# Moving the last three V-projection units into the first attention group's idle output slots, with earlier weight loads, an earlier output-bank switch and per-tile layernorm statistics in the last group

A Trainium2 kernel in raw Bass, reviewed for correctness before it was run.

## The reference

~~~python
import numpy as np
import jax
import jax.numpy as jnp
def _softmax(x, axis=-1):
    return jax.nn.softmax(x, axis=axis)
def _gelu(x):
    return jax.nn.gelu(x, approximate=True)
def _silu(x):
    return jax.nn.silu(x)
def _sigmoid(x):
    return jax.nn.sigmoid(x)
def _layernorm(x, axis=-1, eps=1e-05):
    m = jnp.mean(x, axis=axis, keepdims=True)
    v = jnp.var(x, axis=axis, keepdims=True)
    return (x - m) / jnp.sqrt(v + eps)
def _scatter_add(tgt, idx, src, axis=0):
    return tgt.at[idx].add(src)
def _segment_sum(src, seg, n):
    return jax.ops.segment_sum(src, seg, n)
kernel_name = 'mk_seq_preln_d1_jaxref_r8_ad7ada'
def setup_inputs(seed: int=0):
    np.random.seed(seed)
    _w = jnp.asarray
    def _L0_attn_setup():
        import jax, jax.numpy as jnp
        import numpy as np
        HIDDEN = 512
        NH = 32
        NKV = 8
        HD = 128
        GS = 128
        BASE = 10000.0
        B, S = (2, 256)
        def _dequant(codes, scales):
            w = codes.astype(jnp.float32) - 8.0
            return w * jnp.repeat(scales, GS, axis=0)
        def _rope(x):
            s, d = (x.shape[2], x.shape[3])
            pos = jnp.arange(s, dtype=jnp.float32)
            inv_freq = 1.0 / BASE ** (jnp.arange(0, d, 2, dtype=jnp.float32) / d)
            f = pos[:, None] * inv_freq[None, :]
            cos = jnp.cos(f)[None, None]
            sin = jnp.sin(f)[None, None]
            xe = x[..., ::2]
            xo = x[..., 1::2]
            re = xe * cos - xo * sin
            ro = xo * cos + xe * sin
            return jnp.stack([re, ro], axis=-1).reshape(x.shape)
        key = jax.random.key(seed)
        ks = jax.random.split(key, 9)
        def codes(k, i, o):
            return jax.random.randint(k, (i, o), 0, 16, dtype=jnp.int32)
        def scales(k, i, o):
            return jax.random.uniform(k, (i // GS, o), dtype=jnp.float32) * 0.02
        return {'hidden_states': jax.random.normal(ks[0], (B, S, HIDDEN), jnp.float32), 'q_codes': codes(ks[1], HIDDEN, NH * HD), 'q_scales': scales(ks[2], HIDDEN, NH * HD), 'k_codes': codes(ks[3], HIDDEN, NKV * HD), 'k_scales': scales(ks[4], HIDDEN, NKV * HD), 'v_codes': codes(ks[5], HIDDEN, NKV * HD), 'v_scales': scales(ks[6], HIDDEN, NKV * HD), 'o_codes': codes(ks[7], NH * HD, HIDDEN), 'o_scales': scales(ks[8], NH * HD, HIDDEN)}
    _L0_attn_in = _L0_attn_setup()
    def _L0_ffn_setup():
        import jax, jax.numpy as jnp
        import numpy as np
        HD, M = (512, 1792)
        key = jax.random.key(seed)
        k_x, k_g, k_u, k_d = jax.random.split(key, 4)
        scale = 1.0 / np.sqrt(HD)
        x = jax.random.normal(k_x, (4, 256, HD), dtype=jnp.float16)
        W_gate = jax.random.normal(k_g, (M, HD), dtype=jnp.float16) * jnp.float16(scale)
        W_up = jax.random.normal(k_u, (M, HD), dtype=jnp.float16) * jnp.float16(scale)
        W_down = jax.random.normal(k_d, (HD, M), dtype=jnp.float16) * jnp.float16(1.0 / np.sqrt(M))
        return {'x': x, 'W_gate': W_gate, 'W_up': W_up, 'W_down': W_down}
    _L0_ffn_in = _L0_ffn_setup()
    _d = {'L0_attn_hidden_states': _L0_attn_in['hidden_states'], 'L0_attn_q_codes': _L0_attn_in['q_codes'], 'L0_attn_q_scales': _L0_attn_in['q_scales'], 'L0_attn_k_codes': _L0_attn_in['k_codes'], 'L0_attn_k_scales': _L0_attn_in['k_scales'], 'L0_attn_v_codes': _L0_attn_in['v_codes'], 'L0_attn_v_scales': _L0_attn_in['v_scales'], 'L0_attn_o_codes': _L0_attn_in['o_codes'], 'L0_attn_o_scales': _L0_attn_in['o_scales'], 'L0_ffn_W_gate': _L0_ffn_in['W_gate'], 'L0_ffn_W_up': _L0_ffn_in['W_up'], 'L0_ffn_W_down': _L0_ffn_in['W_down']}
    _x0 = _d['L0_attn_hidden_states']
    _d['L0_attn_hidden_states'] = jax.random.normal(jax.random.fold_in(jax.random.key(seed), 1), (4, 256, 512), dtype=_x0.dtype)
    del _x0
    return _d
def reference(L0_attn_hidden_states, L0_attn_q_codes, L0_attn_q_scales, L0_attn_k_codes, L0_attn_k_scales, L0_attn_v_codes, L0_attn_v_scales, L0_attn_o_codes, L0_attn_o_scales, L0_ffn_W_gate, L0_ffn_W_up, L0_ffn_W_down):
    def _L0_attn_ref(hidden_states, q_codes, q_scales, k_codes, k_scales, v_codes, v_scales, o_codes, o_scales):
        import jax, jax.numpy as jnp
        import numpy as np
        HIDDEN = 512
        NH = 32
        NKV = 8
        HD = 128
        GS = 128
        BASE = 10000.0
        B, S = (2, 256)
        def _dequant(codes, scales):
            w = codes.astype(jnp.float32) - 8.0
            return w * jnp.repeat(scales, GS, axis=0)
        def _rope(x):
            s, d = (x.shape[2], x.shape[3])
            pos = jnp.arange(s, dtype=jnp.float32)
            inv_freq = 1.0 / BASE ** (jnp.arange(0, d, 2, dtype=jnp.float32) / d)
            f = pos[:, None] * inv_freq[None, :]
            cos = jnp.cos(f)[None, None]
            sin = jnp.sin(f)[None, None]
            xe = x[..., ::2]
            xo = x[..., 1::2]
            re = xe * cos - xo * sin
            ro = xo * cos + xe * sin
            return jnp.stack([re, ro], axis=-1).reshape(x.shape)
        b, s, _ = hidden_states.shape
        q = hidden_states @ _dequant(q_codes, q_scales)
        k = hidden_states @ _dequant(k_codes, k_scales)
        v = hidden_states @ _dequant(v_codes, v_scales)
        q = q.reshape(b, s, NH, HD).transpose(0, 2, 1, 3)
        k = k.reshape(b, s, NKV, HD).transpose(0, 2, 1, 3)
        v = v.reshape(b, s, NKV, HD).transpose(0, 2, 1, 3)
        q = _rope(q)
        k = _rope(k)
        rf = NH // NKV
        k = jnp.repeat(k, rf, axis=1)
        v = jnp.repeat(v, rf, axis=1)
        scale = HD ** (-0.5)
        causal = jnp.tril(jnp.ones((s, s), dtype=bool))
        mask = jnp.where(causal, 0.0, -jnp.inf).astype(q.dtype)
        scores = jnp.einsum('bhqd,bhkd->bhqk', q, k) * scale + mask[None, None]
        attn = jax.nn.softmax(scores, axis=-1)
        out = jnp.einsum('bhqk,bhkd->bhqd', attn, v)
        out = out.transpose(0, 2, 1, 3).reshape(b, s, NH * HD)
        return out @ _dequant(o_codes, o_scales)
    def _L0_ffn_ref(x, W_gate, W_up, W_down):
        import jax, jax.numpy as jnp
        import numpy as np
        HD, M = (512, 1792)
        gate = jnp.einsum('bsh,mh->bsm', x, W_gate)
        up = jnp.einsum('bsh,mh->bsm', x, W_up)
        h = jax.nn.silu(gate) * up
        out = jnp.einsum('bsm,hm->bsh', h, W_down)
        return out
    x = L0_attn_hidden_states
    x = x + _L0_attn_ref(_layernorm(x, axis=-1), L0_attn_q_codes, L0_attn_q_scales, L0_attn_k_codes, L0_attn_k_scales, L0_attn_v_codes, L0_attn_v_scales, L0_attn_o_codes, L0_attn_o_scales)
    x = x + _L0_ffn_ref(_layernorm(x, axis=-1), L0_ffn_W_gate, L0_ffn_W_up, L0_ffn_W_down)
    return x
_drawn_inputs = setup_inputs
def setup_inputs(seed=0):
    import zlib
    import numpy as np
    out = dict(_drawn_inputs(seed))
    spreads = {}
    factors = {}
    for name, (base, spread) in spreads.items():
        noise = np.random.default_rng([zlib.crc32(name.encode()), seed]).standard_normal(out[name].shape)
        drawn = base * np.exp(spread * noise) if base else spread * noise
        out[name] = jnp.asarray(drawn.astype(out[name].dtype))
    for name, factor in factors.items():
        out[name] = (out[name] * factor).astype(out[name].dtype)
    return out
~~~

## The kernel before

This version passed the check below.

Parts that the change does not touch are left out, as marked.

~~~python
from contextlib import ExitStack
import concourse.bass as bass
from concourse import mybir
F32 = mybir.dt.float32
F32R = mybir.dt.float32r
F16 = mybir.dt.float16
I32 = mybir.dt.int32
ALU = mybir.AluOpType
ACT = mybir.ActivationFunctionType
P = 128
BATCH, SEQ, HID = 4, 256, 512
TOK = BATCH * SEQ
TT = TOK // P
KT = HID // P
NH, NKV = 32, 8
HPG = NH // NKV
FFN = 1792
MT = FFN // P
LATE_LN = 4
GU_AHEAD = 4
MH = MT // 2
HALF = 512
NHALF = TOK // HALF
STEPS = 2 * BATCH
EX = 2
UNITS = 1 + HPG
TRI = P + SEQ
SCALE = P ** -0.5
EPS = 1e-5
OFFSET = -8.0
MASKED = -3.0e38
def f(ap):
    return ap.bitcast(F32)
def layer_kernel(nc, x, qc, qs, kc, ks, es, vc, vs, oc, os_, wg, wu, wd, rope_cos, rope_sin, causal, eye, out):
    v_hi_d = nc.dram_tensor("v_hi_scratch", (NKV, TT, P, P), F32, kind="Internal").ap()
    v_lo_d = nc.dram_tensor("v_lo_scratch", (NKV, TT, P, P), F32, kind="Internal").ap()
    with ExitStack() as whole:
        def sem(name):
            return whole.enter_context(nc.semaphore(name))
        def sb(name, shape, dt, ctx=whole):
            return ctx.enter_context(nc.sbuf_tensor(name, shape, dt))
        def bank(name):
            return whole.enter_context(nc.psum_tensor(name, [P, HALF], F32))
# ... lines 44 to 89 left out
        def after_tile(g, s, j, i):
            return 4 * STEPS * g + (4 * s + 2 * j + i + 1)
        def after_step(g, s):
            return STEPS * g + (s + 1)
        def after_unit(g, half, w):
            return 2 * UNITS * g + (UNITS * half + w + 1)
        def after_weight(g, w):
            return UNITS * g + (w + 1)
        def after_out(g, b, i):
            return TT * g + (2 * b + i + 1)
        def out_bank(s, last):
            return ps_unit[0] if last and 4 <= s <= STEPS else ps_po
        def issued(s, first, last):
            if s < 0:
                return {-1: [(0, 1, 0)], -2: [] if first else [(0, 0, 3), (0, 0, 4)]}[s]
            if s < 3:
                return {0: [(0, 1, 1)], 1: [(0, 1, 2)], 2: [(0, 1, 3), (0, 1, 4)]}[s]
            return [] if last or s >= STEPS else {3: [(1, 0, 0)], 4: [(1, 0, 1)], 5: [(1, 0, 2)], 6: [(1, 0, 3), (1, 0, 4)],
                                                  7: [(1, 1, 0)]}[s]
        def late(s, first, last):
# ... lines 110 to 131 left out
        rows_2 = [rot[0][:], rot[1][:], tot[0][:], tot[1][:]]
        banks_1 = ps_t + ps_s
        banks_2 = [ps_unit, ps_t + [ps_po, ps_unit[2]]]
        TP = TT // 2
        def tiles(part):
            return range(TP * part, TP * part + TP)
        def stats_dve(dve, n, part):
            def aggregate(t):
                dve.wait_ge(ln_bn, TT * n + t + 1)
                dve.bn_aggr(mv[:, t, :], bn[:, t, :]).then_inc(ln_mv, 1)
            for t in tiles(part):
                if n == 0:
                    dve.wait_ge(d_x[t], 16)
                dve.bn_stats(bn[:, t, :], acc[:, t, :]).then_inc(ln_bn, 1)
                if t > TP * part:
                    aggregate(t - 1)
            aggregate(TP * part + TP - 1)
            dve.wait_ge(ln_mv, TT * n + TP * part + TP)
            dve.tensor_scalar(ln[:, 0, TP * part:TP * part + TP], mv[:, TP * part:TP * part + TP, 1], EPS, None,
                              ALU.add).then_inc(ln_var, 1)
        def sqrt_act(act, n, part):
            act.wait_ge(ln_var, 2 * n + part + 1)
            own = slice(TP * part, TP * part + TP)
            act.activation(ln[:, 1, own], ln[:, 0, own], ACT.Sqrt).then_inc(ln_sqrt, 1)
        def rstd_dve(dve, n, part):
            v, root, y, a, b, c = (ln[:, i, TP * part:TP * part + TP] for i in range(6))
            k = 5 * (2 * n + part)
            dve.wait_ge(ln_sqrt, 2 * n + part + 1)
# ... lines 160 to 216 left out
        def gate_up(pe, n):
            half = slice(n // MT * HALF, (n // MT + 1) * HALF)
            for a, banks in enumerate((ps_gate, ps_up)):
                pe.wait_ge(f_wcast, 2 * n + a + 1)
                if n % MT == 0:
                    pe.wait_ge(ln_lo, TT + TP * (n // MT + 1))
                if n >= 2:
                    pe.wait_ge(f_h, n - 1)
                for k in range(KT):
                    for part in (xn_hi, xn_lo):
                        mm = pe.matmul(banks[n % 2][:], gu_w[n % 2][:, a, k, :], part[:, k, half],
                                       start=(k == 0 and part is xn_hi), stop=(k == KT - 1 and part is xn_lo))
                mm.then_inc(f_gu, 1)
        attn_scope = whole.enter_context(ExitStack())
        def sba(name, shape, dt):
# ... lines 232 to 261 left out
        rows_1 = [prob_rows + [rot[0][:], rot[1][:]],
                  prob_rows + [k_codes[:].bitcast(F32).rearrange("p k d -> p (k d)"), k_scale_row]]
        def vw_cols(k):
            return slice(k * HALF, (k + 1) * HALF)
        cols = [slice(0, P), slice(P, TRI)]
# ... lines 267 to 272 left out
                return k_hi[:, half, :], k_lo[:, half, :]
            return q_hi[:, w - 1, half, :], q_lo[:, w - 1, half, :]
        def twice(table):
            return table[:].rearrange("p (a s) -> p a s", a=1).broadcast_to([P, 2, SEQ])
        def two(ap):
            return ap.rearrange("p (a s) -> p a s", a=2)
        def slot(half, w):
            return (UNITS * half + w) % 2
        with nc.Block() as block:
            @block.sync
            def _(sp):
                def load_x(part):
                    for t in tiles(part):
                        sp.dma_start(acc[:, t, :], x[t]).then_inc(d_x[t], 16)
                def load_e(g):
                    sp.dma_start(e_next[:].rearrange("p w k -> p (w k)"),
                                 es[bass.ds(g, 1)].rearrange("g p n -> (g p) n")).then_inc(d_es, 16)
                def load_kq(g):
                    sp.dma_start(k_codes[:], kc[bass.ds(g, 1)].rearrange("g p k d -> (g p) k d")).then_inc(d_kw, 16)
                    sp.dma_start(k_scale[:, EX:].rearrange("p k d -> p (k d)"),
# ... lines 293 to 315 left out
                load_vw(0)
                sp.wait_ge(w_lo, UNITS)
                load_vw(1)
                sp.wait_ge(vw_lo, KT)
                load_oc(0)
                load_os(0)
                for n in range(2 * TT):
                    c, t = n // TT, n % TT
                    if n == TT:
                        for i in range(4):
                            sp.wait_ge(d_vout[i], 32 * 2)
                        for b in range(BATCH):
                            load_v(0, b)
                    sp.wait_ge(v_lo, n + 1)
                    for src, dst in ((v_out_hi, v_hi_d), (v_out_lo, v_lo_d)):
                        sp.dma_start(dst[4 * c:4 * c + 4, t].rearrange("g p d -> p g d"),
                                     f(src[n % 4]).rearrange("p (g d) -> p g d", g=4)).then_inc(d_vout[n % 4], 16)
                load_kq(1)
                sp.wait_ge(e_copy, 1)
                load_e(1)
                for i in range(4):
                    sp.wait_ge(d_vout[i], 32 * 4)
                def body(g, first, last):
                    if not first and not last:
                        sp.wait_ge(w_lo, after_weight(g, UNITS - 1))
                        load_kq(g + 1)
                        sp.wait_ge(e_copy, g + 1)
                        load_e(g + 1)
                    if not last:
                        sp.wait_ge(o_prod, HPG * g + HPG)
                        load_oc(g + 1)
                    if not first:
                        sp.wait_ge(pv_mm, after_step(g, 0) - 1)
                        load_v(g, BATCH - 1)
                    if not last:
# ... lines 351 to 353 left out
                        for b in range(BATCH - 1):
                            sp.wait_ge(pv_mm, after_step(g, 2 * b + 1))
                            load_v(g + 1, b)
                groups(sp, body)
                sp.wait_ge(w_lo, after_weight(NKV - 1, UNITS - 1))
                for a in range(2):
                    sp.dma_start(gate_16[a].rearrange("p m k c -> p (m k c)"), wg[a]).then_inc(d_gu, 16)
# ... lines 361 to 365 left out
            def _(act):
                def copy(out, in_):
                    return act.activation(out, in_, ACT.Copy)
                def unit_base(g, half, w):
                    act.wait_ge(u_mm, after_unit(g, half, w))
                    if earlier(g) or half or w >= 2:
                        act.wait_ge(u_swap, 2 * (after_unit(g, half, w) - 2))
                        act.wait_ge(u_cos, after_unit(g, half, w) - 2)
                    copy(tot[slot(half, w)][:], ps_unit[0][:]).then_inc(u_base, 1)
                def unit_swap(g, half, w):
                    n = slot(half, w)
                    act.wait_ge(u_acc, EX * after_unit(g, half, w))
                    if earlier(g) or half or w >= 2:
                        act.wait_ge(u_lo, after_unit(g, half, w) - 2)
                    copy(rot[n][0:64, :], tot[n][64:128, :]).then_inc(u_swap, 1)
                    copy(rot[n][64:128, :], tot[n][0:64, :]).then_inc(u_swap, 1)
                def unit_hi(g, half, w):
                    hi, _ = u_bufs(half, w)
                    act.wait_ge(u_rot, after_unit(g, half, w))
                    if earlier(g):
                        act.wait_ge(s_mm, after_head(g - 1, 4 * half + 3, 1))
                    elif half and w:
                        act.wait_ge(d_vout[w - 1], 32 * 4)
                    copy(hi, rot[slot(half, w)][:]).then_inc(u_hi, 1)
                def weight_hi(g, w):
                    codes, prod, hi, _ = w_bufs(w)
                    act.wait_ge(d_kw if w == 0 else d_qw, 32 * (g + 1))
                    if earlier(g):
                        act.wait_ge(u_mm, after_unit(g - 1, 1, w))
                    act.activation(hi[:, 0:EX], codes[:, 0:EX], ACT.Copy, bias=OFFSET).then_inc(w_hi, 1)
                    act.wait_ge(w_prod, after_weight(g, w))
                    copy(hi[:, EX:], prod[:, EX:]).then_inc(w_hi, 1)
                def out_weights_hi(heads):
                    for h in heads:
                        copy(wo_hi[:, h, :], o_scale[:, h, :]).then_inc(o_hi, 1)
                def v_weights_hi(c, k):
                    act.wait_ge(vw_prod, KT * c + k + 1)
                    copy(vw_hi_sb[c][:, vw_cols(k)], vw_prods[c][:, vw_cols(k)]).then_inc(vw_hi, 1)
                sqrt_act(act, 0, 0)
                xn_hi_act(act, 0, 0, banks_1)
                for w in range(3):
                    weight_hi(0, w)
# ... lines 408 to 415 left out
                unit_swap(0, 0, 1)
                weight_hi(0, 4)
                unit_hi(0, 0, 0)
                unit_base(0, 0, 2)
                unit_swap(0, 0, 2)
                unit_hi(0, 0, 1)
                for n in range(2 * TT):
                    act.wait_ge(v_mm, n + 1)
                    if n >= 4:
                        act.wait_ge(d_vout[n % 4], 32 * (n // 4))
                    copy(v_out_hi[n % 4], ps_s[n % 2][:]).then_inc(v_hi, 1)
                    if n < 2:
                        unit_base(0, 0, n + 3)
                        unit_swap(0, 0, n + 3)
                        unit_hi(0, 0, n + 2)
                    if n == 2:
                        unit_hi(0, 0, UNITS - 1)
                    if 3 <= n < 3 + KT:
                        v_weights_hi(1, n - 3)
                unit_base(0, 1, 0)
                def body(g, first, last):
                    for s in range(STEPS + (3 if last else 0)):
                        if (not first or s >= 2) and s - 2 < STEPS:
                            act.wait_ge(pv_mm, after_step(g, s - 2))
                            if not first or s >= 6:
                                act.wait_ge(o_mm, after_out(g, (s - 2) // 2 - 2, 1))
                            copy(at_hi[:, ((s - 2) // 2) % 2, 2 * (s % 2):2 * (s % 2) + 2, :], two(ps_po[:])).then_inc(pv_hi, 1)
                        if last and s == STEPS:
                            sqrt_act(act, 1, 0)
# ... lines 445 to 448 left out
                        if (not first or s >= 1) and s - 1 < STEPS:
                            for j in range(2):
                                act.wait_ge(t_mm, after_head(g, s - 1, j))
                                if not first or s >= 2:
                                    act.wait_ge(pv_mm, after_step(g, s - 2))
                                copy(pt_hi[:, j, :], ps_t[j][:, 0:TRI]).then_inc(t_hi, 1)
                        if s < STEPS:
                            for j in range(2):
# ... lines 457 to 459 left out
                                    c = 2 * j + i
                                    act.activation(p, p, ACT.Exp, bias=nmax[:, s % 2, c:c + 1], scale=SCALE,
                                                   accum_out=rsum[:, s % 2, c:c + 1]).then_inc(s_exp, 1)
                                if j == 0:
                                    for dg, half, w in mid(s, first, last):
                                        unit_base(g + dg, half, w)
                        if s == 2:
                            act.wait_ge(o_prod, HPG * g + HPG)
                            if not first:
                                act.wait_ge(o_mm, after_out(g - 1, BATCH - 1, 1))
                            out_weights_hi((0, 1))
                        for dg, half, w in mid(s - 1, first, last) + late(s, first, last):
                            unit_hi(g + dg, half, w)
                        for dg, half, w in mid(s, first, last):
                            unit_swap(g + dg, half, w)
                        for dg, half, w in issued(s, first, last)[-1:]:
                            unit_base(g + dg, half, w)
# ... lines 477 to 484 left out
            def _(dve):
                def lo_part(out, full, hi):
                    return dve.tensor_tensor(out, full, f(hi), ALU.subtract)
                def product(codes, scale):
                    return dve.scalar_tensor_tensor(out=scale, in0=codes, scalar=OFFSET, in1=scale, op0=ALU.add, op1=ALU.mult)
                def weight_prod(g, w):
                    codes, scale, _, _ = w_bufs(w)
                    dve.wait_ge(d_kw if w == 0 else d_qw, 32 * (g + 1))
                    product(codes[:, EX:], scale[:, EX:]).then_inc(w_prod, 1)
                def out_prod(g, h):
                    dve.wait_ge(d_oc, 16 * (g + 1))
                    dve.wait_ge(d_os, 16 * (g + 1))
                    product(o_codes[:, h, :], o_scale[:, h, :]).then_inc(o_prod, 1)
                def next_scales(g):
                    dve.wait_ge(d_es, 16 * (g + 1))
                    if earlier(g):
                        dve.wait_ge(u_acc, EX * after_unit(g - 1, 1, UNITS - 1))
                    dve.tensor_copy(e_scale[:], e_next[:]).then_inc(e_copy, 1)
                def out_weights_lo(g, h):
                    dve.wait_ge(o_hi, HPG * g + h + 1)
                    lo_part(wo_lo[:, h, :], o_scale[:, h, :], wo_hi[:, h, :]).then_inc(o_lo_v, 1)
                def unit_gather(g, half, w):
                    n, done = slot(half, w), EX * (after_unit(g, half, w) - 1)
                    if half == 0 and w == 0:
                        dve.wait_ge(e_copy, g + 1)
                    dve.wait_ge(u_base, after_unit(g, half, w))
                    for k in range(EX):
                        if k:
# ... lines 513 to 515 left out
                                                 op0=ALU.mult, op1=ALU.add).then_inc(u_acc, 1)
                def unit_add(g, half, w):
                    n = slot(half, w)
                    dve.wait_ge(u_cos, after_unit(g, half, w))
                    dve.wait_ge(u_sin, after_unit(g, half, w))
                    dve.tensor_tensor(rot[n][:], rot_c[n][:], rot[n][:], ALU.add).then_inc(u_rot, 1)
                def v_weights(c, k):
                    dve.wait_ge(d_vw[c], 32)
                    product(vw_codes[c][:, vw_cols(k)], vw_prods[c][:, vw_cols(k)]).then_inc(vw_prod, 1)
                def v_weights_lo(c, k):
                    dve.wait_ge(vw_hi, KT * c + k + 1)
                    lo_part(vw_lo_sb[c][:, vw_cols(k)], vw_prods[c][:, vw_cols(k)], vw_hi_sb[c][:, vw_cols(k)]).then_inc(vw_lo, 1)
                stats_dve(dve, 0, 0)
                rstd_dve(dve, 0, 0)
                normalise_tiles(dve, 0, 0, rows_1[0])
# ... lines 531 to 544 left out
                xn_lo_dve(dve, 0, 1, banks_1)
                for k in range(KT):
                    v_weights_lo(0, k)
                unit_add(0, 0, 0)
                unit_gather(0, 0, 2)
                unit_add(0, 0, 1)
                for n in range(2 * TT):
                    dve.wait_ge(v_hi, n + 1)
                    lo_part(v_out_lo[n % 4], ps_s[n % 2][:], v_out_hi[n % 4]).then_inc(v_lo, 1)
                    if n < 2:
                        unit_gather(0, 0, n + 3)
                        unit_add(0, 0, n + 2)
                    if n == 2:
                        unit_add(0, 0, UNITS - 1)
                    if 3 <= n < 3 + KT:
                        v_weights(1, n - 3)
                    if 4 <= n < 4 + KT:
                        v_weights_lo(1, n - 4)
                for h in range(HPG):
                    out_prod(0, h)
                def add_out(g, s, last):
                    dve.wait_ge(o_mm, TT * g + (s - 2))
                    tile = acc[:, (s - 3) % TT, :]
                    dve.tensor_tensor(tile, tile, out_bank(s, last)[:], ALU.add).then_inc(o_add, 1)
                def body(g, first, last):
                    for s in range(STEPS + (3 if last else 0)):
                        if s == 4 and not last:
                            next_scales(g + 1)
                        for dg, half, w in late(s, first, last):
                            unit_gather(g + dg, half, w)
                        if (not first or s >= 2) and s - 2 < STEPS:
                            dve.wait_ge(pv_hi, after_step(g, s - 2))
                            at = ((s - 2) // 2) % 2, slice(2 * (s % 2), 2 * (s % 2) + 2)
                            lo_part(at_lo[:, at[0], at[1], :], two(ps_po[:]), at_hi[:, at[0], at[1], :]).then_inc(pv_lo, 1)
                        if s == 3:
                            out_weights_lo(g, 2)
# ... lines 581 to 600 left out
                        if (not first or s >= 1) and s - 1 < STEPS:
                            for j in range(2):
                                dve.wait_ge(t_hi, after_head(g, s - 1, j))
                                lo_part(pt_lo[:, j, :], ps_t[j][:, 0:TRI], pt_hi[:, j, :]).then_inc(t_lo, 1)
                        for w in weights_of(s, last):
                            weight_prod(g + 1, w)
                        if s in (0, 1) and not first:
                            out_prod(g, s + 2)
                        if s in (5, 7) and not last:
                            out_prod(g + 1, (s - 5) // 2)
                        for dg, half, w in mid(s, first, last):
                            unit_gather(g + dg, half, w)
                        if not first or s >= 3:
                            add_out(g, s, last)
                        for dg, half, w in mid(s - 1, first, last) + late(s, first, last):
                            unit_add(g + dg, half, w)
                        if s < STEPS:
                            for j in range(2):
                                dve.wait_ge(s_exp, after_tile(g, s, j, 1))
                                dve.reciprocal(rinv[:, s % 2, 2 * j:2 * j + 2], rsum[:, s % 2, 2 * j:2 * j + 2]).then_inc(s_inv, 1)
                            for j in range(2):
                                dve.wait_ge(s_inv, after_head(g, s, j))
                                for i in range(2):
                                    p = prob[s % 2][:, j, cols[i]]
                                    c = 2 * j + i
                                    dve.tensor_scalar(p, p, rinv[:, s % 2, c:c + 1], None, ALU.mult).then_inc(s_nrm, 1)
                        if last and s == STEPS - 1:
                            dve.wait_ge(o_add, after_out(g, 1, 1))
                            stats_dve(dve, 1, 0)
                        if last and s == STEPS:
                            rstd_dve(dve, 1, 0)
                            dve.wait_ge(u_lo, after_unit(g, 1, UNITS - 1))
                            normalise_tiles(dve, 1, 0, rows_2)
                        if last and s > STEPS:
                            hidden(dve, s - STEPS - 1)
                groups(dve, body)
            @block.gpsimd
            def _(pool):
                def lo_part(out, full, hi):
                    return pool.tensor_tensor(out, full, f(hi), ALU.subtract)
                def unit_cos_sin(g, half, w):
                    n = slot(half, w)
                    pool.wait_ge(u_acc, EX * after_unit(g, half, w))
                    if earlier(g) or half or w >= 2:
                        pool.wait_ge(u_rot, after_unit(g, half, w) - 2)
                    pool.tensor_tensor(two(rot_c[n][:]), two(tot[n][:]), twice(cos_sb), ALU.mult).then_inc(u_cos, 1)
                    pool.wait_ge(u_swap, 2 * after_unit(g, half, w))
                    pool.tensor_tensor(two(rot[n][:]), two(rot[n][:]), twice(sin_sb), ALU.mult).then_inc(u_sin, 1)
                def unit_lo(g, half, w):
                    hi, lo = u_bufs(half, w)
                    pool.wait_ge(u_hi, after_unit(g, half, w))
                    lo_part(lo, rot[slot(half, w)][:], hi).then_inc(u_lo, 1)
                def weight_lo(g, w):
                    _, prod, hi, lo = w_bufs(w)
                    pool.wait_ge(w_hi, 2 * after_weight(g, w))
                    lo_part(lo, prod[:, EX:], hi[:, EX:]).then_inc(w_lo, 1)
                for w in range(3):
                    weight_lo(0, w)
# ... lines 659 to 666 left out
                def body(g, first, last):
                    for s in range(STEPS):
                        for dg, half, w in late(s, first, last):
                            unit_cos_sin(g + dg, half, w)
                        if s == 2:
                            for h in (0, 1):
                                pool.wait_ge(o_hi, HPG * g + h + 1)
                                lo_part(wo_lo[:, h, :], o_scale[:, h, :], wo_hi[:, h, :]).then_inc(o_lo_p, 1)
                        for dg, half, w in mid(s - 1, first, last) + late(s, first, last):
                            unit_lo(g + dg, half, w)
# ... lines 677 to 680 left out
                    if last:
                        pool.wait_ge(d_gu, 4 * 16)
                        pool.wait_ge(u_mm, after_unit(g, 1, UNITS - 1))
                        for n in range(GU_AHEAD):
                            gate_up_cast(pool, n)
                groups(pool, body)
            @block.tensor
            def _(pe):
                def three(out, a_hi, a_lo, b_hi, b_lo, first, last):
                    pe.matmul(out, a_hi, b_hi, start=first, stop=False)
                    pe.matmul(out, a_hi, b_lo, start=False, stop=False)
                    return pe.matmul(out, a_lo, b_hi, start=False, stop=last)
                def project_codes(g, half, w):
# ... lines 694 to 696 left out
                    for k in range(EX):
                        if earlier(g) or half or w:
                            pe.wait_ge(u_acc, EX * (after_unit(g, half, w) - 2) + k + 1)
                        pe.matmul(ps_unit[1 + k][:], hi[:, k, :], xn_hi[:, k, tokens], start=True, stop=False)
                        pe.matmul(ps_unit[1 + k][:], hi[:, k, :], xn_lo[:, k, tokens], start=False, stop=True)
                def project_products(g, half, w):
                    _, _, hi, lo = w_bufs(w)
                    tokens = slice(half * HALF, (half + 1) * HALF)
                    if earlier(g) or half or w:
                        pe.wait_ge(u_base, after_unit(g, half, w) - 1)
                    for k in range(EX, KT):
                        mm = three(ps_unit[0][:], hi[:, k, :], lo[:, k - EX, :], xn_hi[:, k, tokens], xn_lo[:, k, tokens],
                                   k == EX, k == KT - 1)
                    mm.then_inc(u_mm, 1)
                def project(g, half, w):
                    project_codes(g, half, w)
                    project_products(g, half, w)
                pe.wait_ge(d_id, 16)
                xn_pe(pe, 0, 0, rows_1[0], banks_1)
                pe.wait_ge(ln_lo, TP)
                project(0, 0, 0)
                project(0, 0, 1)
                xn_pe(pe, 0, 1, rows_1[1], banks_1)
                project(0, 0, 2)
                pe.wait_ge(ln_lo, TT)
                for n in range(2 * TT):
                    c, t = n // TT, n % TT
                    if n >= 2:
                        pe.wait_ge(v_lo, n - 1)
                    for k in range(KT):
                        if t == 0:
                            pe.wait_ge(vw_lo, KT * c + k + 1)
                        tok, wc = slice(t * P, (t + 1) * P), vw_cols(k)
                        mm = three(ps_s[n % 2][:], xn_hi[:, k, tok], xn_lo[:, k, tok],
                                   vw_hi_sb[c][:, wc], vw_lo_sb[c][:, wc], k == 0, k == KT - 1)
                    mm.then_inc(v_mm, 1)
                    if n < 2:
                        project(0, 0, n + 3)
                project(0, 1, 0)
                def output(g, s, last):
                    b, i = (s - 3) // 2, (s - 3) % 2
                    if i == 0 or out_bank(s, last) is ps_po:
                        pe.wait_ge(pv_lo, after_step(g, min(s - 2, STEPS - 1)))
                    if last and (4 < s <= STEPS or s > STEPS + 1):
                        pe.wait_ge(o_add, TT * g + (s - 3))
                    gw = g if b >= 0 else g - 1
                    for h in range(HPG):
                        if h == 0:
                            pe.wait_ge(o_lo_p, 2 * gw + 2)
                        if h >= 2:
                            pe.wait_ge(o_lo_v, 2 * gw + h - 1)
                        q = slice(i * P, (i + 1) * P)
                        mm = three(out_bank(s, last)[:], at_hi[:, b % 2, h, q], at_lo[:, b % 2, h, q], wo_hi[:, h, :], wo_lo[:, h, :],
                                   h == 0, h == HPG - 1)
                    mm.then_inc(o_mm, 1)
                def scores(g, s, first):
                    b = s // 2
                    half, at = b // 2, (b % 2) * SEQ
                    for j in range(2):
                        h = 2 * (s % 2) + j
                        pe.wait_ge(u_lo, after_unit(g, half, 1 + h))
                        if not first or s >= 1:
                            pe.wait_ge(s_max, after_tile(g, s - 1, j, 1))
                        else:
                            pe.wait_ge(v_lo, 2 * TT)
                        for i in range(2):
                            q, kk = slice(at + i * P, at + (i + 1) * P), slice(at, at + (i + 1) * P)
                            mm = three(ps_s[j][:, cols[i]], q_hi[:, h, half, q], q_lo[:, h, half, q],
                                       k_hi[:, half, kk], k_lo[:, half, kk], True, True)
                        mm.then_inc(s_mm, 1)
                def transposes(g, s, first):
                    for j in range(2):
# ... lines 769 to 771 left out
                        for n in range(3):
                            mm = pe.transpose(ps_t[j][:, n * P:(n + 1) * P], prob[s % 2][:, j, n * P:(n + 1) * P], ident[:])
                        mm.then_inc(t_mm, 1)
                def values(g, s, first, last):
                    b = s // 2
                    pe.wait_ge(d_vin[b], 32 * (g + 1))
                    pe.wait_ge(t_lo, after_head(g, s, 1))
                    if last and s >= 3:
                        pe.wait_ge(pv_lo, after_step(g, s - 1))
                    elif not first or s >= 2:
                        pe.wait_ge(o_add, TT * g + (s - 1))
                    elif s >= 1:
                        pe.wait_ge(pv_lo, after_step(g, s - 1))
                    for n in range(2):
                        out = ps_po[:] if n == 0 else two(ps_po[:])[:, :, P:SEQ]
                        kcols = slice(0, SEQ) if n == 0 else slice(SEQ, TRI)
                        if n == 0:
                            out = two(ps_po[:])
                        mm = three(out, vg_hi[:, 2 * b + n, :], vg_lo[:, 2 * b + n, :],
                                   pt_hi[:, :, kcols], pt_lo[:, :, kcols], n == 0, n == 1)
                    mm.then_inc(pv_mm, 1)
                def body(g, first, last):
                    for s in range(STEPS + (3 if last else 0)):
# ... lines 795 to 804 left out
                        for dg, half, w in units if not mid(s, first, last) else []:
                            project_codes(g + dg, half, w)
                        if last and s == STEPS + 1:
                            gate_up(pe, 0)
                        if last and s == STEPS + 2:
                            gate_up(pe, 1)
                        if not first or s >= 3:
                            output(g, s, last)
                        for dg, half, w in units:
                            if mid(s, first, last):
                                project_codes(g + dg, half, w)
                            project_products(g + dg, half, w)
                        if (not first or s >= 1) and s - 1 < STEPS:
                            if s == 0:
                                values(g - 1, STEPS - 1, False, False)
# ... lines 820 to 830 left out
        with nc.Block() as block:
            @block.sync
            def _(sp):
                sp.dma_start(wd_16[:], wd).then_inc(d_wd, 16)
                for t in range(TT):
                    sp.wait_ge(f_add, t + 1)
                    sp.dma_start(out[t], acc[:, t, :]).then_inc(d_out, 16)
                sp.wait_ge(d_out, 16 * TT)
            @block.scalar
            def _(act):
                def hidden_hi(n):
                    act.wait_ge(f_h, n + 1)
                    if n == MT:
                        act.wait_ge(f_dn, TP)
                    act.activation(h_hi[:, n % MT, :], hh[n % 2][:], ACT.Copy).then_inc(f_hi, 1)
                for n in range(NHALF * MT):
# ... lines 847 to 858 left out
            def _(dve):
# ... lines 860 to 862 left out
                def down_add(t):
                    dve.wait_ge(f_dn, t + 1)
                    dve.tensor_tensor(acc[:, t, :], acc[:, t, :], ps_dn[t % 2][:], ALU.add).then_inc(f_add, 1)
                for n in range(NHALF * MT):
                    if n == MT:
# ... lines 868 to 874 left out
                    if n == LATE_LN - 2:
                        dve.wait_ge(o_add, TT * NKV)
                        stats_dve(dve, 1, 1)
                    if n == LATE_LN - 1:
# ... lines 879 to 894 left out
            def _(pe):
                for n in range(NHALF * MT):
# ... lines 897 to 904 left out
                    for t in tiles(hf):
                        if t >= 2:
                            pe.wait_ge(f_add, t - 1)
                        for m in range(MT):
                            if t == TP * hf:
                                pe.wait_ge(f_lo, MT * hf + m + 1)
                            for part in (h_hi, h_lo):
                                mm = pe.matmul(ps_dn[t % 2][:], part[:, m, (t % TP) * P:(t % TP + 1) * P], wd_32[:, m, :],
                                               start=(m == 0 and part is h_hi), stop=(m == MT - 1 and part is h_lo))
                        mm.then_inc(f_dn, 1)
def kernel(**inputs):
    import numpy as np
# ... lines 917 to 947 left out
    args = [nc.dram_tensor(n, v.shape, mybir.dt.from_np(v.dtype), kind="ExternalInput").ap() for n, v in arrays.items()]
    y = nc.dram_tensor("y", (TT, P, HID), F32, kind="ExternalOutput").ap()
# ... lines 950 to 953 left out
~~~

## The change

The first group has no output projection in steps 0 to 2, so the last three of the sixteen V units run there on the otherwise idle `ps_po` bank, and scores can start after thirteen units. Group 1's K/Q weight and scale loads move ahead of the late V stores, and the group-0 output-weight products move into the V loop. In the last group the step-3 output also goes to `ps_unit[0]`, so the values matmuls stop waiting for its add. The statistics for the second layernorm are taken one tile per step and only aggregated at step 7.

~~~diff
--- before.py
+++ after.py
@@ -17,8 +17,9 @@
 FFN = 1792
 MT = FFN // P
 LATE_LN = 4
 GU_AHEAD = 4
+V_EARLY = 2 * TT - 3
 MH = MT // 2
 HALF = 512
 NHALF = TOK // HALF
 STEPS = 2 * BATCH
@@ -97,9 +98,9 @@
             return UNITS * g + (w + 1)
         def after_out(g, b, i):
             return TT * g + (2 * b + i + 1)
         def out_bank(s, last):
-            return ps_unit[0] if last and 4 <= s <= STEPS else ps_po
+            return ps_unit[0] if last and 3 <= s <= STEPS else ps_po
         def issued(s, first, last):
             if s < 0:
                 return {-1: [(0, 1, 0)], -2: [] if first else [(0, 0, 3), (0, 0, 4)]}[s]
             if s < 3:
@@ -134,22 +135,23 @@
         banks_2 = [ps_unit, ps_t + [ps_po, ps_unit[2]]]
         TP = TT // 2
         def tiles(part):
             return range(TP * part, TP * part + TP)
-        def stats_dve(dve, n, part):
-            def aggregate(t):
+        def stats_tile(dve, n, t):
+            if n == 0:
+                dve.wait_ge(d_x[t], 16)
+            dve.bn_stats(bn[:, t, :], acc[:, t, :]).then_inc(ln_bn, 1)
+        def stats_finish(dve, n, part):
+            for t in tiles(part):
                 dve.wait_ge(ln_bn, TT * n + t + 1)
                 dve.bn_aggr(mv[:, t, :], bn[:, t, :]).then_inc(ln_mv, 1)
-            for t in tiles(part):
-                if n == 0:
-                    dve.wait_ge(d_x[t], 16)
-                dve.bn_stats(bn[:, t, :], acc[:, t, :]).then_inc(ln_bn, 1)
-                if t > TP * part:
-                    aggregate(t - 1)
-            aggregate(TP * part + TP - 1)
             dve.wait_ge(ln_mv, TT * n + TP * part + TP)
             dve.tensor_scalar(ln[:, 0, TP * part:TP * part + TP], mv[:, TP * part:TP * part + TP, 1], EPS, None,
                               ALU.add).then_inc(ln_var, 1)
+        def stats_dve(dve, n, part):
+            for t in tiles(part):
+                stats_tile(dve, n, t)
+            stats_finish(dve, n, part)
         def sqrt_act(act, n, part):
             act.wait_ge(ln_var, 2 * n + part + 1)
             own = slice(TP * part, TP * part + TP)
             act.activation(ln[:, 1, own], ln[:, 0, own], ACT.Sqrt).then_inc(ln_sqrt, 1)
@@ -275,8 +277,10 @@
         def twice(table):
             return table[:].rearrange("p (a s) -> p a s", a=1).broadcast_to([P, 2, SEQ])
         def two(ap):
             return ap.rearrange("p (a s) -> p a s", a=2)
+        def v_bank(n):
+            return ps_s[n % 2] if n < V_EARLY else ps_po
         def slot(half, w):
             return (UNITS * half + w) % 2
         with nc.Block() as block:
             @block.sync
@@ -320,8 +324,12 @@
                 load_oc(0)
                 load_os(0)
                 for n in range(2 * TT):
                     c, t = n // TT, n % TT
+                    if n == V_EARLY:
+                        load_kq(1)
+                        sp.wait_ge(e_copy, 1)
+                        load_e(1)
                     if n == TT:
                         for i in range(4):
                             sp.wait_ge(d_vout[i], 32 * 2)
                         for b in range(BATCH):
@@ -329,11 +337,8 @@
                     sp.wait_ge(v_lo, n + 1)
                     for src, dst in ((v_out_hi, v_hi_d), (v_out_lo, v_lo_d)):
                         sp.dma_start(dst[4 * c:4 * c + 4, t].rearrange("g p d -> p g d"),
                                      f(src[n % 4]).rearrange("p (g d) -> p g d", g=4)).then_inc(d_vout[n % 4], 16)
-                load_kq(1)
-                sp.wait_ge(e_copy, 1)
-                load_e(1)
                 for i in range(4):
                     sp.wait_ge(d_vout[i], 32 * 4)
                 def body(g, first, last):
                     if not first and not last:
@@ -397,8 +402,13 @@
                     copy(hi[:, EX:], prod[:, EX:]).then_inc(w_hi, 1)
                 def out_weights_hi(heads):
                     for h in heads:
                         copy(wo_hi[:, h, :], o_scale[:, h, :]).then_inc(o_hi, 1)
+                def v_part_hi(n):
+                    act.wait_ge(v_mm, n + 1)
+                    if n >= 4:
+                        act.wait_ge(d_vout[n % 4], 32 * (n // 4))
+                    copy(v_out_hi[n % 4], v_bank(n)[:]).then_inc(v_hi, 1)
                 def v_weights_hi(c, k):
                     act.wait_ge(vw_prod, KT * c + k + 1)
                     copy(vw_hi_sb[c][:, vw_cols(k)], vw_prods[c][:, vw_cols(k)]).then_inc(vw_hi, 1)
                 sqrt_act(act, 0, 0)
@@ -418,13 +428,10 @@
                 unit_hi(0, 0, 0)
                 unit_base(0, 0, 2)
                 unit_swap(0, 0, 2)
                 unit_hi(0, 0, 1)
-                for n in range(2 * TT):
-                    act.wait_ge(v_mm, n + 1)
-                    if n >= 4:
-                        act.wait_ge(d_vout[n % 4], 32 * (n // 4))
-                    copy(v_out_hi[n % 4], ps_s[n % 2][:]).then_inc(v_hi, 1)
+                for n in range(V_EARLY):
+                    v_part_hi(n)
                     if n < 2:
                         unit_base(0, 0, n + 3)
                         unit_swap(0, 0, n + 3)
                         unit_hi(0, 0, n + 2)
@@ -462,12 +469,16 @@
                                                    accum_out=rsum[:, s % 2, c:c + 1]).then_inc(s_exp, 1)
                                 if j == 0:
                                     for dg, half, w in mid(s, first, last):
                                         unit_base(g + dg, half, w)
+                        if first and s < 3:
+                            v_part_hi(V_EARLY + s)
                         if s == 2:
                             act.wait_ge(o_prod, HPG * g + HPG)
                             if not first:
                                 act.wait_ge(o_mm, after_out(g - 1, BATCH - 1, 1))
+                            else:
+                                act.wait_ge(v_mm, 2 * TT)
                             out_weights_hi((0, 1))
                         for dg, half, w in mid(s - 1, first, last) + late(s, first, last):
                             unit_hi(g + dg, half, w)
                         for dg, half, w in mid(s, first, last):
@@ -518,8 +529,11 @@
                     n = slot(half, w)
                     dve.wait_ge(u_cos, after_unit(g, half, w))
                     dve.wait_ge(u_sin, after_unit(g, half, w))
                     dve.tensor_tensor(rot[n][:], rot_c[n][:], rot[n][:], ALU.add).then_inc(u_rot, 1)
+                def v_part_lo(n):
+                    dve.wait_ge(v_hi, n + 1)
+                    lo_part(v_out_lo[n % 4], v_bank(n)[:], v_out_hi[n % 4]).then_inc(v_lo, 1)
                 def v_weights(c, k):
                     dve.wait_ge(d_vw[c], 32)
                     product(vw_codes[c][:, vw_cols(k)], vw_prods[c][:, vw_cols(k)]).then_inc(vw_prod, 1)
                 def v_weights_lo(c, k):
@@ -547,11 +561,10 @@
                     v_weights_lo(0, k)
                 unit_add(0, 0, 0)
                 unit_gather(0, 0, 2)
                 unit_add(0, 0, 1)
-                for n in range(2 * TT):
-                    dve.wait_ge(v_hi, n + 1)
-                    lo_part(v_out_lo[n % 4], ps_s[n % 2][:], v_out_hi[n % 4]).then_inc(v_lo, 1)
+                for n in range(V_EARLY):
+                    v_part_lo(n)
                     if n < 2:
                         unit_gather(0, 0, n + 3)
                         unit_add(0, 0, n + 2)
                     if n == 2:
@@ -559,10 +572,10 @@
                     if 3 <= n < 3 + KT:
                         v_weights(1, n - 3)
                     if 4 <= n < 4 + KT:
                         v_weights_lo(1, n - 4)
-                for h in range(HPG):
-                    out_prod(0, h)
+                    if TT <= n < TT + HPG:
+                        out_prod(0, n - TT)
                 def add_out(g, s, last):
                     dve.wait_ge(o_mm, TT * g + (s - 2))
                     tile = acc[:, (s - 3) % TT, :]
                     dve.tensor_tensor(tile, tile, out_bank(s, last)[:], ALU.add).then_inc(o_add, 1)
@@ -611,8 +624,10 @@
                         for dg, half, w in mid(s, first, last):
                             unit_gather(g + dg, half, w)
                         if not first or s >= 3:
                             add_out(g, s, last)
+                        else:
+                            v_part_lo(V_EARLY + s)
                         for dg, half, w in mid(s - 1, first, last) + late(s, first, last):
                             unit_add(g + dg, half, w)
                         if s < STEPS:
                             for j in range(2):
@@ -623,11 +638,13 @@
                                 for i in range(2):
                                     p = prob[s % 2][:, j, cols[i]]
                                     c = 2 * j + i
                                     dve.tensor_scalar(p, p, rinv[:, s % 2, c:c + 1], None, ALU.mult).then_inc(s_nrm, 1)
+                        if last and 4 <= s < STEPS:
+                            dve.wait_ge(o_add, TT * g + (s - 3))
+                            stats_tile(dve, 1, s - 4)
                         if last and s == STEPS - 1:
-                            dve.wait_ge(o_add, after_out(g, 1, 1))
-                            stats_dve(dve, 1, 0)
+                            stats_finish(dve, 1, 0)
                         if last and s == STEPS:
                             rstd_dve(dve, 1, 0)
                             dve.wait_ge(u_lo, after_unit(g, 1, UNITS - 1))
                             normalise_tiles(dve, 1, 0, rows_2)
@@ -710,35 +727,39 @@
                     mm.then_inc(u_mm, 1)
                 def project(g, half, w):
                     project_codes(g, half, w)
                     project_products(g, half, w)
+                def v_unit(n):
+                    c, t = n // TT, n % TT
+                    for k in range(KT):
+                        if t == 0:
+                            pe.wait_ge(vw_lo, KT * c + k + 1)
+                        tok, wc = slice(t * P, (t + 1) * P), vw_cols(k)
+                        mm = three(v_bank(n)[:], xn_hi[:, k, tok], xn_lo[:, k, tok],
+                                   vw_hi_sb[c][:, wc], vw_lo_sb[c][:, wc], k == 0, k == KT - 1)
+                    mm.then_inc(v_mm, 1)
                 pe.wait_ge(d_id, 16)
                 xn_pe(pe, 0, 0, rows_1[0], banks_1)
                 pe.wait_ge(ln_lo, TP)
                 project(0, 0, 0)
                 project(0, 0, 1)
                 xn_pe(pe, 0, 1, rows_1[1], banks_1)
                 project(0, 0, 2)
                 pe.wait_ge(ln_lo, TT)
-                for n in range(2 * TT):
-                    c, t = n // TT, n % TT
+                for n in range(V_EARLY):
                     if n >= 2:
                         pe.wait_ge(v_lo, n - 1)
-                    for k in range(KT):
-                        if t == 0:
-                            pe.wait_ge(vw_lo, KT * c + k + 1)
-                        tok, wc = slice(t * P, (t + 1) * P), vw_cols(k)
-                        mm = three(ps_s[n % 2][:], xn_hi[:, k, tok], xn_lo[:, k, tok],
-                                   vw_hi_sb[c][:, wc], vw_lo_sb[c][:, wc], k == 0, k == KT - 1)
-                    mm.then_inc(v_mm, 1)
+                    v_unit(n)
                     if n < 2:
                         project(0, 0, n + 3)
                 project(0, 1, 0)
                 def output(g, s, last):
                     b, i = (s - 3) // 2, (s - 3) % 2
                     if i == 0 or out_bank(s, last) is ps_po:
                         pe.wait_ge(pv_lo, after_step(g, min(s - 2, STEPS - 1)))
-                    if last and (4 < s <= STEPS or s > STEPS + 1):
+                    if last and s == 3:
+                        pe.wait_ge(u_base, after_unit(g, 1, UNITS - 1))
+                    if last and (3 < s <= STEPS or s > STEPS + 1):
                         pe.wait_ge(o_add, TT * g + (s - 3))
                     gw = g if b >= 0 else g - 1
                     for h in range(HPG):
                         if h == 0:
@@ -757,9 +778,9 @@
                         pe.wait_ge(u_lo, after_unit(g, half, 1 + h))
                         if not first or s >= 1:
                             pe.wait_ge(s_max, after_tile(g, s - 1, j, 1))
                         else:
-                            pe.wait_ge(v_lo, 2 * TT)
+                            pe.wait_ge(v_lo, V_EARLY)
                         for i in range(2):
                             q, kk = slice(at + i * P, at + (i + 1) * P), slice(at, at + (i + 1) * P)
                             mm = three(ps_s[j][:, cols[i]], q_hi[:, h, half, q], q_lo[:, h, half, q],
                                        k_hi[:, half, kk], k_lo[:, half, kk], True, True)
@@ -775,14 +796,14 @@
                 def values(g, s, first, last):
                     b = s // 2
                     pe.wait_ge(d_vin[b], 32 * (g + 1))
                     pe.wait_ge(t_lo, after_head(g, s, 1))
-                    if last and s >= 3:
+                    if last and s >= 2:
                         pe.wait_ge(pv_lo, after_step(g, s - 1))
                     elif not first or s >= 2:
                         pe.wait_ge(o_add, TT * g + (s - 1))
-                    elif s >= 1:
-                        pe.wait_ge(pv_lo, after_step(g, s - 1))
+                    else:
+                        pe.wait_ge(v_lo, V_EARLY + s + 2)
                     for n in range(2):
                         out = ps_po[:] if n == 0 else two(ps_po[:])[:, :, P:SEQ]
                         kcols = slice(0, SEQ) if n == 0 else slice(SEQ, TRI)
                         if n == 0:
@@ -809,8 +830,14 @@
                         if last and s == STEPS + 2:
                             gate_up(pe, 1)
                         if not first or s >= 3:
                             output(g, s, last)
+                        else:
+                            if s == 1:
+                                pe.wait_ge(v_lo, V_EARLY + s)
+                            if s == 2:
+                                pe.wait_ge(pv_lo, after_step(g, 0))
+                            v_unit(V_EARLY + s)
                         for dg, half, w in units:
                             if mid(s, first, last):
                                 project_codes(g + dg, half, w)
                             project_products(g + dg, half, w)
~~~

## The check

The check is the build for the chip, then a run in the instruction-level simulator with its race detector on. The run must end, and the outputs must be finite and agree with the reference within bounds. The ways it can end:

A. it passes
B. a data race: two accesses to the same memory (SBUF, PSUM or DRAM) that nothing orders, a PSUM bank conflict among them
C. a semaphore race: a wait that different increments can meet, or an increment or clear that is not ordered with a wait and can change what the wait sees
D. deadlock or hang: instructions wait on each other for ever, whether the build finds the cycle, the simulator stops, or the run times out
E. NaN or inf turns up in an output or on the way
F. wrong values: finite, but they differ from the reference by more than the check allows
G. a read of memory that was never written or still holds another tile's data, or an access out of bounds
H. the build refuses the kernel: no space, an operand or instruction that the hardware rules do not allow, or a check of the builder such as low-precision accumulation
I. the chip stops the program with an error

## The review, before the run

`V_EARLY` is 13. Units 13, 14 and 15 run in steps 0, 1 and 2 of group 0 on PE, ACT and DVE alike.

**`ps_po` in group 0.** The Trainium skill's PSUM page says two engines on one bank and quadrant collide even when both only read, so every hand-over counts.
- Step 0: unit 13 needs no wait, because earlier phases use `ps_t`, `ps_s` and `ps_unit`.
- Step 1: unit 14 waits `v_lo` >= 14. `values(0,0)` then waits `V_EARLY + s + 2` = 15.
- Step 2: unit 15 waits `pv_lo` >= 1. `values(0,1)` waits `v_lo` >= 16.
- Step 3: `output` waits `pv_lo` >= 2, and `values(0,2)` waits `o_add` >= 1.
- DVE reads a V unit from the bank only after `v_hi`, so it never overlaps ACT's read of that unit.

`ps_s`: unit 12 is the last user, and scores wait `v_lo` >= 13. Safe.

**Deadlock.**
- ACT runs `v_part_hi` after exp(s). DVE runs `v_part_lo` after t_lo(s-1) and before the reciprocals.
- A cycle would need scores(s) to follow values(s-1) on PE. The maxima can only sit in the omitted DVE lines ahead of t_lo, so scores(s) must already precede values(s-1), or the old version would hang.
- In step 2, unit 15 needs only the `pv_hi`/`pv_lo` pair near the top of that step. The projection behind it feeds the `unit_base` that ACT issues after `v_part_hi(15)`, so no loop closes.
- SP blocks on `v_lo` 14 to 16 before its group body. `load_kq(1)` and `load_e(1)` are now issued before those waits. The loads from body(0) are first needed by `out_prod(1,0)` in step 5.

**`v_out` slots.**
- Unit 13 reuses slot 1 after `d_vout[1]` >= 96, when units 1, 5 and 9 are stored.
- The slots apparently share memory with the half-1 query buffers. `unit_hi(0,1,w)` still waits `d_vout[w-1]` >= 128, and the stores it needs depend only on V work ACT and DVE have already passed.

**Earlier loads and products.**
- `load_kq(1)` follows `w_lo` >= 5 and `v_lo` >= 13. DVE finishes V weight set 1 by n = 7, so codes and scales are free.
- `e_next` is protected by `e_copy` >= 1.
- `out_prod(0,h)` at n = 8..11 waits `d_oc` and `d_os`, issued before SP's V loop. The `o_prod` count stays four.

**V weight storage, the least trusted place.** `vw_hi_sb[1]` and `vw_lo_sb[1]` are now read until step 2, and their declarations are not shown.
- Sizes suggest they share with `wo_*` or `at_*`. If `wo_*`, `act.wait_ge(v_mm, 2 * TT)` before `out_weights_hi` covers it; `v_part_hi(15)` has already waited for the same count.
- If `at_*`, the step-2 copy into `at_hi` would land before unit 15 reads its weights, giving finite wrong values. The wait on all sixteen units points to `wo_*`.

**Last group.**
- Step 3 output to `ps_unit[0]` waits `u_base` >= 80, the copy of unit (7,1,4), issued at the end of ACT's step 2. No later unit projection touches that bank.
- Step 4 waits `o_add` >= 57, which is step 3's add. `add_out` takes the same `out_bank`.
- `values(7,2)` needs only `pv_lo` of step 1. The step-2 output was drained before `values(7,1)` through `o_add` >= 56.
- Steps 9 and 10 return to `ps_po`, after `pv_lo` and `o_add` respectively.

**Statistics.**
- At step s, `o_add` >= 56 + s - 3 is exactly the add into tile s - 4, and that tile is final.
- `ln_bn` reaches 12 before the last aggregate; `ln_mv` and `ln_var` counts are unchanged.
- The VectorE page warns that program order does not make a same-engine read-after-write safe. Each dependent pair here has its semaphore wait.

**Other.** DRAM scratch for groups 4 to 7 is complete before `groups`, through `d_vout` >= 128. Each V unit fills a whole bank and opens with `k == 0`. The arithmetic is unchanged, so numerics hold.

Chances: A 80%, B 6%, C 2%, D 5%, E 1%, F 4%, G 1%, H 1%, I 0%.

Forecast: A

## The result

The version passed the check.

## Which parts matter

Each of these was run through the same check:

- the change without its part at lines 401 to 470 (from `def v_weights_hi(c, k):`) of the kernel before: deadlocked ("DeadlockException: Deadlock detected! / simulate(): machine quiescent with 42 timeline(s) still parked — deadlock: /   core 0 I-135: parked on SemWait { wait: SyncWait { sync_type: semaphore, id: 141, ant_name: Some("v_lo"), wait_mode: sem_ge_imm, wait_value: Some(14), wait_reg: None }, receive_overhead_ns: 0 }")
- the change without its part at lines 761 to 813 (from `pe.wait_ge(v_lo, 2 * TT)`) of the kernel before: deadlocked ("DeadlockException: Deadlock detected! / simulate(): machine quiescent with 27 timeline(s) still parked — deadlock: /   core 0 I-135: parked on SemWait { wait: SyncWait { sync_type: semaphore, id: 141, ant_name: Some("v_lo"), wait_mode: sem_ge_imm, wait_value: Some(14), wait_reg: None }, receive_overhead_ns: 0 }")

## Why

The change holds because three V units moved as a set on PE, ACT and DVE, and each new hand-over of a bank has its own wait.

**The move is one unit across engines.** Both runs with a part left out deadlocked, with one instruction parked on `v_lo` >= 14. That is SP's `sp.wait_ge(v_lo, n + 1)` value at `n` = 13.

Without the scores-to-body part on PE, no `v_unit` call follows the early loop. PE reaches `pe.wait_ge(v_lo, 2 * TT)` in the first scores and wants 16, while `v_mm`, and so `v_lo`, ends at 13.

Without the ACT part, ACT keeps its sixteen-trip loop ahead of `unit_base(0, 1, 0)` and of step 0.
- At `n` = 15 ACT would wait for `v_mm` = 16.
- PE gives that only in step 2, after `pe.wait_ge(pv_lo, after_step(g, 0))`.
- That needs ACT's step-2 copy, which lies behind ACT's loop.

This cycle is certain from the printed lines. The message shows `v_lo` stopped already below 14, so something blocked earlier. DVE's or PE's step-0 unit work needing ACT's later `unit_base` fits, but the left-out lines do not settle it.

**`ps_po` in group 0.** Writers and readers alternate.
- Unit 14 starts after `v_lo` >= 14.
- `values(0, 0)` starts after `V_EARLY + s + 2` = 15.
- Unit 15 starts after `pv_lo` >= 1.
- `values(0, 1)` starts after `v_lo` >= 16.

With `+ 1` in place of `+ 2`, `values(0, 0)` could overwrite unit 14 while ACT or DVE still read it (not run). Dropping the `pv_lo` wait before unit 15 could do the same to the values result (not run).

**Earlier loads.** `load_kq(1)` comes after `w_lo` >= 5 and, from trip 12, `v_lo` >= 13. DVE's last use of V weight set 1 is in trip 7. `load_e(1)` follows `e_copy` >= 1.

**`v_out` slots.** ACT keeps `d_vout[n % 4]` >= 32 * (n // 4) for units 13 to 15. `unit_hi` still waits for 128 before it takes the half-1 query buffers. In each step `v_part_hi` stands ahead of `unit_hi`, so the needed store can be issued.

**`ps_unit[0]` in the last group.** The step-3 output waits `u_base` >= 80, the copy of unit (7, 1, 4). If PE projected that unit only after this output, the wait would never end; the run ended. The same output also waits `pv_lo` >= 58, which needs ACT's copy at the top of step 3, and that stands behind the copy of unit (7, 1, 4) in ACT's program order; whether that alone would order the bank was not run. Step 4 waits `o_add` >= 57, the add of step 3, and `add_out` picks its bank through the same `out_bank`. `values(7, 2)` no longer needs the step-3 add, since that output is elsewhere.

**Statistics.** `o_add` >= 56 + s - 3 at step s is exactly the add into tile s - 4. `ln_bn`, `ln_mv` and `ln_var` keep their totals; `stats_finish` waits for the first two and `sqrt_act` for `ln_var`.

**V weights.** Set 1 stays live until unit 15 in step 2. Its declaration is left out, so what it shares memory with is not visible. The pass shows no conflict that the check could see. The added `act.wait_ge(v_mm, 2 * TT)` repeats a count that `v_part_hi(15)` has just waited for, so on ACT it adds no order.

## On a chip

The order of ACT, DVE and PE on `ps_po` and `ps_unit[0]` rests on the waits in the code; the Trainium skill's "PSUM — Partial Sum Buffer" page says that the hardware does not stall on a bank collision but raises an error and may return wrong data. Whether the rearrangement saves any time is shown by nothing above.

## The review in hindsight

The forecast was right, and the deciding step was the trip-by-trip count on `ps_po`: `v_lo` 14, 15 and 16 set against `pv_lo` 1 and 2. With the count `u_base` >= 80 and the match of `o_add` to tile s - 4, it closed the main hazards with numbers from the printed code.

The deadlock argument was weaker. "A cycle would need scores(s) to follow values(s-1) on PE" looks at one possible cycle and partly leans on the old version not hanging; unit 15, the projections and SP were then checked separately. The review's first lines did place units 13 to 15 in the same steps on PE, ACT and DVE, and that agreement is what each shortened run broke. It also named the `pv_hi`/`pv_lo` pair that unit 15 needs, which is one chain that closes when ACT keeps its old loop, though the message shows that something blocked earlier.

Naming the V weight storage as least trusted was fair, since its declaration is left out. The review also saw that `act.wait_ge(v_mm, 2 * TT)` repeats the wait in `v_part_hi(15)`.

## What to carry to other kernels

When work moves from a prologue loop into the steps of a main body, move it on every engine that takes part, except one that, like SP here, has nothing behind its old place that the moved work needs. The two runs with one engine's part left out both deadlocked: in one ACT kept the work at the old place in its program order, and in the other PE never ran the three units while its first scores still waited for all sixteen.

When a bank gains a second user, list writes and reads in order, with the semaphore count each one waits for. Check that the count covers the last reader, reads against reads included, as the PSUM page says that those collide too.
